# A change to a kernel

A Trainium2 kernel in raw Bass. Each change is traced through the code before it is run; then its result is given, and at the end why.

## The inputs

From the reference program:

~~~python
kernel_name = 'mk_decoder_postln_d2_seqx_r8_69ca25'
~~~

The reference program's inputs, by name, type and shape:

~~~text
x: float32 [4, 256, 256]
ctx_512: float32 [4, 256, 64]
L0_attn_w_q: float32 [256, 2048]
L0_attn_b_q: float32 [2048]
L0_attn_w_k: float32 [256, 2048]
L0_attn_b_k: float32 [2048]
L0_attn_w_v: float32 [256, 2048]
L0_attn_b_v: float32 [2048]
L0_attn_w_o: float32 [2048, 256]
L0_attn_b_o: float32 [256]
L0_xattn_Wq: float32 [64, 64]
L0_xattn_Wk: float32 [64, 64]
L0_xattn_gamma_raw: float32 []
L0_ffn_weight: float32 [256, 256]
L0_ffn_scale: float32 [256]
L0_ffn_expert_masks: float32 [32, 256, 256]
L0_ffn_router_w: float32 [32, 256]
L1_attn_Wq: float32 [256, 2048]
L1_attn_Wk: float32 [256, 512]
L1_attn_Wv: float32 [256, 512]
L1_attn_Wo: float32 [2048, 256]
L1_attn_head_scale: float32 [1, 16, 1, 1]
L1_xattn_W_k: float32 [64, 64]
L1_xattn_b_k: float32 [64]
L1_xattn_ln_gamma: float32 [256]
L1_xattn_ln_beta: float32 [256]
L1_ffn_w_router: float32 [256, 16]
L1_ffn_we1: float32 [16, 256, 128]
L1_ffn_we3: float32 [16, 256, 128]
L1_ffn_we2: float32 [16, 128, 256]
L1_ffn_ws1: float32 [256, 512]
L1_ffn_ws3: float32 [256, 512]
L1_ffn_ws2: float32 [512, 256]
~~~

## The kernel

This version passes the check below. Parts that the changes do not touch are left out, as marked.

~~~python
import concourse.bass as bass
from concourse import mybir
from contextlib import ExitStack
F32 = mybir.dt.float32
F32R = mybir.dt.float32r
BF16 = mybir.dt.bfloat16
ALU = mybir.AluOpType
ACT = mybir.ActivationFunctionType
AX = mybir.AxisListType
P = 128
B, T, D = 4, 256, 256
NT = B * T // P
KC = D // P
NTOK = B * T
HALF = NTOK // 2
BANK = 512
HEADS, DH = 16, 128
# ... lines 18 to 28 left out
class Count:
    def __init__(self, sem):
        self.sem, self.base, self.n = sem, 0, 0
    def inc(self, instruction):
        instruction.then_inc(self.sem, 1)
        self.n += 1
        return self.base + self.n
# ... lines 36 to 44 left out
def f32(ap):
    return ap.bitcast(F32)
class Chip:
    pass
def decoder(nc, a, out, upto=99):
    with ExitStack() as ctx:
        c = Chip()
        c.nc, c.a, c.out = nc, a, out
        c.sem = lambda name: ctx.enter_context(nc.semaphore(name))
        sb = lambda name, shape, dt=F32: ctx.enter_context(nc.sbuf_tensor(name, shape, dt))
        c.banks = [ctx.enter_context(nc.psum_tensor(f"bank{i}", [P, BANK], F32)) for i in range(8)]
        c.x = sb("x", [P, NT, D])
        c.xt_hi, c.xt_lo = sb("xt_hi", [P, KC, NTOK], F32R), sb("xt_lo", [P, KC, NTOK], F32R)
# ... lines 58 to 65 left out
        c.rt_hi, c.rt_lo = sb("rt_hi", [P, KC, EXPERTS0], F32R), sb("rt_lo", [P, KC, EXPERTS0], F32R)
        c.rows = sb("rows", [P, 5, D])
        c.ffn_weight, c.clipped, c.tern = sb("ffn_weight", [P, KC, D]), sb("clipped", [P, KC, D]), sb("tern", [P, KC, D], BF16)
        c.s_ffn_weight = c.sem("ffn_weight")
# ... lines 70 to 73 left out
        with AttentionWeights(c, 0) as weights:
            setup(c, weights)
            if upto >= 1:
                attention(c, 0, weights)
        with AttentionWeights(c, 1) as weights:
            if upto >= 2:
                graph_and_masked_experts(c, weights)
            if upto >= 5:
                attention(c, 1, weights)
# ... lines 83 to 86 left out
def dump(c):
    nc = c.nc
    s = c.sem("s_dump")
# ... lines 90 to 98 left out
LOW = slice(DC, 2 * DC)
def mm_stacked(nc, out, stacked, hi, lo, moving):
    for twice, start in ((hi, True), (lo, False)):
# ... lines 102 to 105 left out
def setup(c, weights):
    nc, a = c.nc, c.a
    with ExitStack() as ctx:
        sb = lambda name, shape, dt=F32: ctx.enter_context(nc.sbuf_tensor(name, shape, dt))
        ctx_nat = sb("ctx_nat", [P, NT, 2, DC])
        ctxt_hi, ctxt_lo = sb("ctxt_hi", [P, NTOK], F32R), sb("ctxt_lo", [P, NTOK], F32R)
        w_nat = sb("w_nat", [DC, 3, 2, DC])
        wt, qt = sb("wt", [P, 3, 2, DC], F32R), sb("qt", [P, NTOK], F32R)
        kt_hi, kt_lo = sb("kt_hi", [P, NTOK], F32R), sb("kt_lo", [P, NTOK], F32R)
        kv = sb("kv", [P, NT, P])
        bias_nat = sb("bias_nat", [3 * HEADS, DH])
        bk_col = sb("bk_col", [P, 1])
        r_nat = sb("r_nat", [EXPERTS0, D])
        causal_f = sb("causal_f", [P, P])
        g_raw, g_exp, g_den = sb("g_raw", [P, 1]), sb("g_exp", [P, 1]), sb("g_den", [P, 1])
        s_x, s_ctx, s_w, s_const, s_bias, s_rows = (c.sem(f"su_{n}") for n in ("x", "ctx", "w", "const", "bias", "rows"))
        s_twice = c.sem("su_twice")
        s_tr = c.sem("su_tr")
        s_hi = c.sem("su_hi")
        s_lo = c.sem("su_lo")
        bank = c.banks
        with nc.Block() as block:
# ... lines 128 to 134 stand in the diff
                sp.dma_start(r_nat[:], a["L0_ffn_router_w"]).then_inc(s_w, 16)
                for i, n in enumerate(("b_q", "b_k", "b_v")):
                    sp.dma_start(bias_nat[i * HEADS:(i + 1) * HEADS], a[f"L0_attn_{n}"].rearrange("(h d) -> h d", d=DH)).then_inc(s_w, 16)
                weights.first_loads(sp)
                sp.dma_start(causal_f[:], a["causal"]).then_inc(s_bias, 16)
                for i in range(2):
                    sp.dma_start(bk_col[i * DC:(i + 1) * DC], a["L1_xattn_b_k"].rearrange("(d o) -> d o", o=1)).then_inc(s_bias, 16)
                sp.dma_start(c.ffn_weight[:], a["L0_ffn_weight"].rearrange("(k p) i -> p k i", p=P)).then_inc(c.s_ffn_weight, 16)
                sp.dma_start(g_raw[:], a["L0_xattn_gamma_raw"].partition_broadcast(P)).then_inc(s_bias, 16)
                sp.dma_start(c.rows[:, ROW_BK, 0:DC], a["L1_xattn_b_k"].partition_broadcast(P)).then_inc(s_rows, 16)
                sp.dma_start(c.rows[:, ROW_BK, DC:P], a["L1_xattn_b_k"].partition_broadcast(P)).then_inc(s_rows, 16)
                for r, n in ((ROW_BO, "L0_attn_b_o"), (ROW_SCALE, "L0_ffn_scale"), (ROW_GAMMA, "L1_xattn_ln_gamma"), (ROW_BETA, "L1_xattn_ln_beta")):
                    sp.dma_start(c.rows[:, r], a[n].partition_broadcast(P)).then_inc(s_rows, 16)
# ... lines 148 to 156 stand in the diff
                pe.wait_ge(s_twice, 1)
                for h in range(2):
                    for t in range(4):
                        last = nc.tensor.transpose(bank[h][:, t * P:(t + 1) * P], ctx_nat[:, 4 * h + t].rearrange("p a d -> p (a d)"), c.ident[:])
                    last.then_inc(s_tr, 1)
                pe.wait_ge(s_twice, 2)
                for i in range(3):
                    nc.tensor.transpose(bank[2][:, i * DC:(i + 1) * DC], w_nat[:, i].rearrange("p a d -> p (a d)"), c.ident[0:DC, 0:DC])
                pe.wait_ge(s_w, 7 * 16)
                nc.tensor.transpose(bank[2][:, 192:192 + 3 * HEADS], bias_nat[:], c.ident[0:3 * HEADS, 0:3 * HEADS])
                for k in range(KC):
# ... lines 168 to 171 left out
                for i in range(3):
                    for h in range(2):
                        n = 2 * i + h
                        b = bank[(7, 0, 1, 2, 3, 4)[n]]
                        cols = slice(h * HALF, (h + 1) * HALF)
                        mm_stacked(nc, b[:], wt[:, i].rearrange("k a n -> k (a n)"), ctxt_hi[:, cols], ctxt_lo[:, cols], False).then_inc(s_tr, 1)
                for h in range(2):
                    for t in range(4):
                        cols = slice((4 * h + t) * P, (4 * h + t + 1) * P)
# ... lines 181 to 183 left out
                for b in range(B):
                    for h in range(2):
                        cols = slice(b * T + h * P, b * T + (h + 1) * P)
                        keys = slice(b * T, (b + 1) * T)
                        last = mm_stacked(nc, bank[(7, 0, 1, 2)[b]][:, h * T:(h + 1) * T], qt[:, cols], kt_hi[:, keys], kt_lo[:, keys], False)
                    last.then_inc(s_tr, 1)
            @block.scalar
            def _(act):
# ... lines 192 to 198 stand in the diff
                act.wait_ge(s_tr, 7)
                small = bank[2][:, 0:3 * DC].rearrange("k (i n) -> k i n", i=3)
                nc.scalar.activation(wt[:, :, 0], small, ACT.Copy)
                nc.scalar.activation(wt[:, :, 1], small, ACT.Copy)
                nc.scalar.activation(c.bias_t[:], bank[2][:, 192:192 + 3 * HEADS], ACT.Copy)
                hi.inc(nc.scalar.activation(c.rt_hi[:], bank[2][:, 256:256 + KC * EXPERTS0].rearrange("p (k e) -> p k e", k=KC), ACT.Copy))
                act.wait_ge(s_const, 16)
                nc.scalar.activation(c.ident_bf[:], c.ident[:], ACT.Copy)
                act.wait_ge(s_bias, 64)
                nc.scalar.activation(c.causal[:], causal_f[:], ACT.Copy)
                g = nc.scalar.activation(g_exp[:], g_raw[:], ACT.Exp, scale=-1.0)
                hi.inc(g)
                for i in range(3):
                    for h in range(2):
# ... lines 213 to 215 left out
                        dst = (qt, kt_hi, c.kvt_hi)[i][:, h * HALF:(h + 1) * HALF]
                        if i < 2:
                            hi.inc(nc.scalar.activation(dst, b[:], ACT.Copy))
                        else:
                            hi.inc(nc.scalar.activation(dst, b[:], ACT.Identity, bias=bk_col[:]))
                for h in range(2):
                    act.wait_ge(s_lo, 15 + h)
                    hi.inc(nc.scalar.activation(c.kv_hi[:, 4 * h:4 * h + 4], kv[:, 4 * h:4 * h + 4], ACT.Copy))
                for b in range(B):
                    act.wait_ge(s_tr, 16 + b)
                    src = bank[(7, 0, 1, 2)[b]][:].rearrange("p (h n) -> p h n", h=2)
                    nc.scalar.activation(c.sim[:, 2 * b:2 * b + 2], src, ACT.Copy, scale=1.0 / 16)
            @block.vector
            def _(dve):
                lo = Count(s_lo)
# ... lines 231 to 238 stand in the diff
                    lo.inc(nc.vector.tensor_tensor(ctxt_lo[:, cols], bank[h][:], f32(ctxt_hi[:, cols]), ALU.subtract))
                dve.wait_ge(s_hi, 7)
                small = bank[2][LOW, 0:3 * DC].rearrange("k (i n) -> k i n", i=3)
                nc.vector.tensor_tensor(wt[LOW, :, 0], small, f32(wt[LOW, :, 0]), ALU.subtract)
                lo.inc(nc.vector.tensor_tensor(wt[LOW, :, 1], small, f32(wt[LOW, :, 1]), ALU.subtract))
                lo.inc(nc.vector.tensor_tensor(c.rt_lo[:], bank[2][:, 256:256 + KC * EXPERTS0].rearrange("p (k e) -> p k e", k=KC),
                                               f32(c.rt_hi[:]), ALU.subtract))
                for i in range(3):
                    for h in range(2):
# ... lines 248 to 250 left out
                        cols = slice(h * HALF, (h + 1) * HALF)
                        if i == 0:
                            lo.inc(nc.vector.tensor_tensor(qt[LOW, cols], b[LOW], f32(qt[LOW, cols]), ALU.subtract))
                        elif i == 1:
                            lo.inc(nc.vector.tensor_tensor(kt_lo[:, cols], b[:], f32(kt_hi[:, cols]), ALU.subtract))
                        else:
                            lo.inc(nc.vector.scalar_tensor_tensor(c.kvt_lo[:, cols], b[:], bk_col[:], f32(c.kvt_hi[:, cols]), ALU.add, ALU.subtract))
                dve.wait_ge(s_rows, 6 * 16)
                for h in range(2):
                    dve.wait_ge(s_tr, 14 + h)
                    lo.inc(nc.vector.tensor_tensor(kv[:, 4 * h:4 * h + 4], bank[5 + h][:].rearrange("p (t n) -> p t n", t=4),
                                                   c.rows[:, ROW_BK, 0:P].unsqueeze(1).broadcast_to([P, 4, P]), ALU.add))
                for h in range(2):
                    dve.wait_ge(s_hi, 15 + h)
                    lo.inc(nc.vector.tensor_tensor(c.kv_lo[:, 4 * h:4 * h + 4], kv[:, 4 * h:4 * h + 4], f32(c.kv_hi[:, 4 * h:4 * h + 4]), ALU.subtract))
                dve.wait_ge(s_hi, 8)
                n = lo.inc(nc.vector.tensor_scalar(g_den[:], g_exp[:], 1.0, None, ALU.add))
                dve.wait_ge(s_lo, n)
                n = lo.inc(nc.vector.reciprocal(c.gamma[:], g_den[:]))
                dve.wait_ge(s_lo, n)
                lo.inc(nc.vector.tensor_scalar(c.one_less[:], c.gamma[:], -1.0, 2.0, ALU.mult, ALU.add))
                nc.vector.tensor_scalar(c.quarter[:], c.gamma[:], 0.25, None, ALU.mult)
            @block.gpsimd
            def _(pool):
                nc.gpsimd.memset(c.half_neg[:], -0.5)
                nc.gpsimd.memset(c.one[:], 1.0)
                pool.wait_ge(s_ctx, 16)
                nc.gpsimd.tensor_copy(ctx_nat[:, :, 1], ctx_nat[:, :, 0]).then_inc(s_twice, 1)
                pool.wait_ge(s_w, 7 * 16)
                nc.gpsimd.tensor_copy(w_nat[:, :, 1], w_nat[:, :, 0]).then_inc(s_twice, 1)
                pool.drain()
                weights.first_splits(pool)
class AttentionWeights:
    def __init__(self, c, layer):
        self.c, self.layer, self.rope = c, layer, layer == 1
        names = [f"L0_attn_w_{n}" for n in "qkvo"] if not self.rope else [f"L1_attn_W{n}" for n in "qkvo"]
        self.dram = {n: c.a[name].rearrange("(k p) n -> p k n", p=P) for n, name in zip("qkv", names)}
        self.dram["o"] = c.a[names[3]].rearrange("(h d) n -> d h n", d=DH)
        self.KVC = DH if self.rope else GROUP * DH
        self.KH = self.KVC // DH
        self.width = {"q": GROUP * DH, "k": self.KVC, "v": self.KVC, "o": GROUP}
    def __enter__(self):
        self.memory = ExitStack()
        sb = lambda name, shape, dt=F32: self.memory.enter_context(self.c.nc.sbuf_tensor(f"a{self.layer}_{name}", shape, dt))
        S = lambda name: self.c.sem(f"a{self.layer}_{name}")
        shape = {n: [P, KC, self.width[n]] for n in "qkv"} | {"o": [DH, GROUP, D]}
        self.raw = {n: sb(f"raw_{n}", shape[n]) for n in "qkvo"}
        self.hi = {n: sb(f"w{n}_hi", shape[n], F32R) for n in "qkvo"}
        self.lo = {n: sb(f"w{n}_lo", shape[n], F32R) for n in "qkvo"}
        self.s_raw = {n: S(f"raw_{n}") for n in "qkvo"}
        self.s_split_proj, self.s_split_v, self.s_split_o = S("split_proj"), S("split_v"), S("split_o")
        self.own = Count(S("pool"))
        if self.rope:
            self.cos, self.sin, self.scale_row = sb("cos", [P, T]), sb("sin", [P, T]), sb("scale_row", [P, HEADS])
            self.s_table = S("table")
# ... lines 306 to 309 left out
    def units(self, h):
        if self.rope and h % GROUP:
# ... lines 312 to 317 left out
    def first_loads(self, sp):
        for n in "kqvo":
            self.load(sp, n, 0)
        if self.rope:
# ... lines 322 to 325 left out
    def split(self, pool, parts, done):
        nc = self.c.nc
        for hi, lo, raw in parts:
            n = self.own.inc(nc.gpsimd.tensor_tensor(hi, raw, self.c.one[:].unsqueeze(1).broadcast_to(list(raw.shape)), ALU.mult))
        pool.wait_ge(self.own.sem, n)
        for hi, lo, raw in parts:
            last = nc.gpsimd.tensor_tensor(lo, raw, f32(hi), ALU.subtract)
        last.then_inc(done, 1)
    def split_proj(self, pool, g, h):
        parts = []
        for n, heads in (("k", self.KH), ("q", GROUP)):
            if (n, 0) in self.units(h):
                pool.wait_ge(self.s_raw[n], (g + h // GROUP) * 16 + 16)
                s = slice((h % heads) * DH, (h % heads + 1) * DH)
                parts.append((self.hi[n][:, :, s], self.lo[n][:, :, s], self.raw[n][:, :, s]))
        self.split(pool, parts, self.s_split_proj)
    def split_all(self, pool, n, g, done):
        pool.wait_ge(self.s_raw[n], g * 16 + 16)
        self.split(pool, [(self.hi[n][:], self.lo[n][:], self.raw[n][:])], done)
# ... lines 345 to 350 stand in the diff
    nc, a = c.nc, c.a
    rope = layer == 1
    KVC, KH, units = weights.KVC, weights.KH, weights.units
    s_raw, s_split_proj, s_split_v, s_split_o = weights.s_raw, weights.s_split_proj, weights.s_split_v, weights.s_split_o
    PROJ_TO = [sum(len(units(i)) for i in range(h)) for h in range(GROUP + 1)]
    PROJ = PROJ_TO[-1]
    VU = 2 if rope else NT
    OU = NT // 2
    RING = 3
# ... lines 360 to 365 left out
    first["v"], first["o"] = n, n + VU
    U = n + VU + OU
    assert U % RING == 0
    BEFORE = U - first["proj", GROUP]
    def number(g, step, u):
        return g * U + (BEFORE + first[step] + u)
    def ring_bank(step, u):
        return c.banks[5 + (BEFORE + first[step] + u) % RING]
    def taken(g, step, u):
        return number(g, step, u) + (RING + 1)
    with ExitStack() as ctx:
        sb = lambda name, shape, dt=F32: ctx.enter_context(nc.sbuf_tensor(f"a{layer}_{name}", shape, dt))
        queries, keys, vals = sb("queries", [DH, NTOK]), sb("keys", [DH, NTOK]), sb("vals", [P, NT, KVC])
# ... lines 379 to 384 left out
        if rope:
            cos, sin, scale_row, s_table = weights.cos, weights.sin, weights.scale_row, weights.s_table
            along, across = (sb(n, [P, 2, HALF]) for n in ("along", "across"))
        else:
            doubled = [weights.raw[n][:].rearrange("p k n -> p (k n)") for n in "qk"]
            similar = [c.sim[:, 4 * half:4 * half + 4].rearrange("p t n -> p (t n)") for half in range(2)]
            work = [sb(f"work{i}", [P, T]) for i in range(2)]
            top8 = sb("top8", [P, 8])
        S = lambda name: c.sem(f"a{layer}_{name}")
        s_proj, s_v, s_pv, s_o = S("proj"), S("v"), S("pv"), S("o")
# ... lines 395 to 400 stand in the diff
        s_pt, s_pt_free = S("pt"), S("pt_free")
        if not rope:
            s_tanh, s_kept, s_kept_t = S("tanh"), S("kept"), S("kept_t")
        s_residual = S("residual")
        s_dve = S("dve")
        def scores_bank(b, q):
            return (0, b * P, P) if q == 0 else (1 + b // 2, (b % 2) * T, T)
        def proj_index(g, h, u):
            return (g + h // GROUP) * PROJ + (PROJ_TO[h % GROUP] + u)
        with nc.Block() as block:
            @block.sync
            def _(sp):
                with sp.Fori(0, GROUPS - 1) as g:
                    sp.wait_ge(s_split_v, g + 1)
                    weights.load(sp, "v", g + 1)
                    sp.wait_ge(s_split_proj, g * GROUP + GROUP)
                    weights.load(sp, "q", g + 1)
                    weights.load(sp, "k", g + 1)
                    sp.wait_ge(s_split_o, g + 1)
                    weights.load(sp, "o", g + 1)
            @block.gpsimd
            def _(pool):
                pool.sem_inc(s_ot_lo, 2)
                def split_proj(g, h):
                    pool.wait_ge(s_proj, proj_index(g, h, len(units(h))))
                    weights.split_proj(pool, g, h)
                def split_v(g):
                    pool.wait_ge(s_v, g * VU + VU)
                    weights.split_all(pool, "v", g, s_split_v)
                def split_o(g):
                    pool.wait_ge(s_o, g * OU + OU)
                    weights.split_all(pool, "o", g, s_split_o)
                def rotate(g, h):
                    for u, (what, half) in enumerate(units(h) if rope else ()):
                        dst = (queries if what == "q" else keys)[:, half * HALF:(half + 1) * HALF]
                        pool.wait_ge(s_taken, taken(g, ("proj", h), u))
                        nc.gpsimd.tensor_tensor(dst, along[:, u % 2], across[:, u % 2], ALU.add).then_inc(s_rope, 1)
                def low(g, h):
                    for half in range(2):
                        pool.wait_ge(s_ot_hi, g * (2 * GROUP) + (2 * h + half + 1))
                        cols = slice(half * HALF, (half + 1) * HALF)
                        nc.gpsimd.tensor_tensor(ot_lo[:, h, cols], attended[:, cols], f32(ot_hi[:, h, cols]), ALU.subtract).then_inc(s_ot_lo, 1)
                def turn(g, more):
# ... lines 444 to 454 left out
                        split_proj(g, 5)
                        rotate(g, 4)
                    low(g, 2)
                    if more:
                        split_o(g)
                        rotate(g, 5)
# ... lines 461 to 466 stand in the diff
                    nc.gpsimd.tensor_tensor(c.x[:], c.x[:], c.rows[:, ROW_BO].unsqueeze(1).broadcast_to([P, NT, D]), ALU.add).then_inc(s_residual, 1)
                    pool.wait_ge(c.s_ffn_weight, 16)
                    nc.gpsimd.tensor_scalar(c.clipped[:], c.ffn_weight[:], 2.0, 1.0, ALU.mult, ALU.min)
                    pool.drain()
                    nc.gpsimd.tensor_scalar(c.ffn_weight[:], c.clipped[:], -1.0, 12582912.0, ALU.max, ALU.add)
                    pool.drain()
                    nc.gpsimd.tensor_scalar(c.tern[:], c.ffn_weight[:], -12582912.0, None, ALU.add)
                with pool.Fori(0, GROUPS - 1) as g:
                    weights.own.enter(g, GROUP + KH + 2)
                    turn(g, True)
                weights.own.leave(GROUPS - 1)
                turn(GROUPS - 1, False)
            @block.tensor
            def _(pe):
                pe.sem_inc(s_proj, PROJ)
                pe.sem_inc(s_v, VU)
                pe.sem_inc(s_o, OU)
                def claim(g, step, u):
                    pe.wait_ge(s_taken, number(g, step, u) + 1)
                    return ring_bank(step, u)
                def proj(g, h, part):
# ... lines 488 to 490 left out
                    for u in part:
                        what, half = units(h)[u]
                        bank = claim(g, ("proj", h), u)
                        hi, lo = weights.hi[what], weights.lo[what]
                        s = (h % (GROUP if what == "q" else KH)) * DH
                        cols = slice(half * HALF, (half + 1) * HALF)
                        for k in range(KC):
                            last = mm3(nc, bank[:], hi[:, k, s:s + DH], lo[:, k, s:s + DH], c.xt_hi[:, k, cols], c.xt_lo[:, k, cols], k == 0, k == KC - 1)
                        last.then_inc(s_proj, 1)
                def values(g):
                    pe.wait_ge(s_split_v, g + 2)
                    per = NT // VU
                    for u in range(VU):
                        bank = claim(g, "v", u)
                        for i in range(per):
                            t = u * per + i
                            cols = slice(t * P, (t + 1) * P)
                            for k in range(KC):
                                last = mm3(nc, bank[:, i * KVC:(i + 1) * KVC], c.xt_hi[:, k, cols], c.xt_lo[:, k, cols], weights.hi["v"][:, k], weights.lo["v"][:, k],
                                           k == 0, k == KC - 1)
                        last.then_inc(s_v, 1)
                def scores(g, h):
                    if rope:
                        pe.wait_ge(s_rope, proj_index(g, h, len(units(h))))
                    elif h > 1:
                        pe.wait_ge(s_taken, taken(g, ("proj", h), len(units(h)) - 1))
                    else:
                        pe.wait_ge(s_taken, taken(g, ("proj", GROUP + 1), len(units(h)) - 1) - U)
                    pe.wait_ge(s_exp, g * (GROUP * NT) + (h + 1) * NT)
                    for q in range(2):
                        for b in range(B):
                            i, at, width = scores_bank(b, q)
                            out = c.banks[i][:, at:at + width]
                            rows = slice(b * T + q * P, b * T + (q + 1) * P)
                            nc.tensor.matmul(out, queries[:, rows], keys[:, b * T:b * T + width], start=True, stop=False)
# ... lines 526 to 541 left out
                def pv(g, h):
                    if h == 0:
                        pe.wait_ge(s_taken, taken(g, "v", VU - 1) - U)
                    for half in range(2):
                        bank = claim(g, ("pv", h), half)
                        for i in range(2):
# ... lines 548 to 550 left out
                            s = slice((h % KH) * DH, (h % KH + 1) * DH)
                            out = bank[:, i * T:(i + 1) * T]
                            nc.tensor.matmul(out, vals[:, 2 * b, s], probs_t[:, at:at + T], start=True, stop=False)
                            last = nc.tensor.matmul(out[:, P:], vals[:, 2 * b + 1, s], probs_t[:, at + T:at + T + P], start=False, stop=True)
                        last.then_inc(s_pv, 1)
                def output(g):
                    pe.wait_ge(s_split_o, g + 1)
                    pe.wait_ge(s_ot_lo, g * (2 * GROUP) + (2 * GROUP + 2))
                    for u in range(OU):
                        bank = claim(g, "o", u)
                        for i in range(2):
                            cols = slice((2 * u + i) * P, (2 * u + i + 1) * P)
                            for h in range(GROUP):
                                last = mm3(nc, bank[:, i * D:(i + 1) * D], ot_hi[:, h, cols], ot_lo[:, h, cols], weights.hi["o"][:, h], weights.lo["o"][:, h],
                                           h == 0, h == GROUP - 1)
                        last.then_inc(s_o, 1)
                def last_output(g, units, heads):
# ... lines 568 to 572 left out
                    for u in units:
                        if 0 in heads:
                            nc.tensor.matmul(c.banks[u][:], c.ident_bf[:], c.zero[:].broadcast_to([P, BANK]), start=True, stop=False)
                        for i in range(2):
                            cols = slice((2 * u + i) * P, (2 * u + i + 1) * P)
                            for h in heads:
                                last = mm3(nc, c.banks[u][:, i * D:(i + 1) * D], ot_hi[:, h, cols], ot_lo[:, h, cols], weights.hi["o"][:, h], weights.lo["o"][:, h],
# ... lines 580 to 582 left out
                def kept_transposes(g):
                    pe.wait_ge(s_kept, 1)
                    pe.wait_ge(s_taken, taken(g, ("pv", GROUP - 1), 1))
# ... lines 586 to 590 left out
                def turn(g, more):
                    for h in range(1, GROUP + 1):
# ... lines 593 to 595 left out
                        early = 0 if rope or not count else count - 1
# ... lines 597 to 604 left out
                    if more:
                        values(g)
                        output(g)
                    else:
                        last_output(g, range(0, 3), range(2, 3))
                        if not rope:
# ... lines 611 to 616 left out
                values(-1)
# ... lines 618 to 621 left out
            def _(act):
                act.sem_inc(s_exp, NT)
                act.sem_inc(s_pt_free, 2)
                def exps(g, h):
                    for q in range(2):
                        for b in range(B):
# ... lines 628 to 631 left out
                            nc.scalar.activation(probs[h % 2][:, i, at:at + width], c.banks[i][:, at:at + width], ACT.Exp, bias=neg_peak[:, n:n + 1],
                                                 scale=SCALE, accum_out=row_sum[:, h % 2, n:n + 1]).then_inc(s_exp, 1)
                def pt(g, h):
                    for i in range(3):
                        act.wait_ge(s_pt, g * (3 * GROUP) + (3 * h + i + 1))
                        nc.scalar.activation(probs_t[:, i * BANK:(i + 1) * BANK], c.banks[3 + (3 * h + i) % 2][:], ACT.Copy).then_inc(s_pt_free, 1)
                def pv(g, h):
                    for half in range(2):
# ... lines 640 to 642 left out
                        act.sem_inc(s_seen, 1)
                        dst, src = attended[:, half * HALF:(half + 1) * HALF], ring_bank(("pv", h), half)[:]
                        if rope:
                            last = nc.scalar.activation(dst, src, ACT.Copy, scale=scale_row[:, bass.ds(g * GROUP + h, 1)])
                        else:
                            last = nc.scalar.activation(dst, src, ACT.Identity, bias=c.bias_t[:, bass.ds(g * GROUP + (h + 2 * HEADS), 1)])
                        last.then_inc(s_attended, 1)
                    for half in range(2):
                        act.wait_ge(s_attended, g * (2 * GROUP) + (2 * h + half + 1))
                        cols = slice(half * HALF, (half + 1) * HALF)
                        nc.scalar.activation(ot_hi[:, h, cols], attended[:, cols], ACT.Copy).then_inc(s_ot_hi, 1)
# ... lines 654 to 657 left out
                def turn(g, more):
                    for h in range(1, GROUP + 1):
                        if more or h < GROUP - 1:
                            exps(g, h)
                        pt(g, h - 1)
                        if not more and h == GROUP - 1:
                            exps(g, h)
                        pv(g, h - 1)
                        if not more and not rope and h == 1:
                            tanhs()
# ... lines 668 to 673 stand in the diff
            @block.vector
            def _(dve):
                own = Count(s_dve)
                dve.sem_inc(s_taken, RING)
                def proj(g, h, u):
                    n = proj_index(g, h, u)
                    what, half = units(h)[u]
                    cols = slice(half * HALF, (half + 1) * HALF)
                    bank = ring_bank(("proj", h), u)
                    dve.wait_ge(s_proj, n + (PROJ + 1))
                    if rope:
# ... lines 685 to 692 left out
                        last.then_inc(s_taken, 1)
                    else:
                        head = g * GROUP + (h + (0 if what == "q" else HEADS))
                        nc.vector.tensor_scalar((queries if what == "q" else keys)[:, cols], bank[:], c.bias_t[:, bass.ds(head, 1)], None,
                                                ALU.add).then_inc(s_taken, 1)
                def values(g, u):
                    per = NT // VU
                    dve.wait_ge(s_v, g * VU + (2 * VU + u + 1))
                    nc.vector.tensor_copy(vals[:, u * per:(u + 1) * per].rearrange("p t n -> p (t n)"), ring_bank("v", u)[:]).then_inc(s_taken, 1)
                def rows_of(i):
                    return (0, B) if i == 0 else (B + 2 * (i - 1), 2)
                def peaks(g, h):
                    for i in range(3):
                        dve.wait_ge(s_scores, g * (3 * GROUP) + (3 * h + i + 1))
                        n, rows = rows_of(i)
                        done = own.inc(nc.vector.tensor_reduce(peak[:, n:n + rows], c.banks[i][:].rearrange("p (r k) -> p r k", r=rows), AX.X, ALU.max))
                        dve.wait_ge(s_dve, done)
                        nc.vector.tensor_scalar(neg_peak[:, n:n + rows], peak[:, n:n + rows], -SCALE, None, ALU.mult).then_inc(s_peak, 1)
                def norm(g, h, i):
                    n, rows = rows_of(i)
                    dve.wait_ge(s_exp, g * (GROUP * NT) + ((h + 1) * NT + n + rows))
                    done = own.inc(nc.vector.reciprocal(row_inv[:, h % 2, n:n + rows], row_sum[:, h % 2, n:n + rows]))
                    dve.wait_ge(s_dve, done)
                    width = BANK // rows
                    for r in range(rows):
# ... lines 718 to 720 left out
                def pv(g, h):
                    dve.wait_ge(s_taken, number(g, ("pv", h), 0) + RING)
                    for half in range(2):
                        dve.wait_ge(s_attended, g * (2 * GROUP) + (2 * h + half + 1))
                        dve.sem_inc(s_taken, 1)
                def output(g, u, bank):
                    dve.wait_ge(s_o, g * OU + (OU + u + 1))
                    rows = c.x[:, 2 * u:2 * u + 2].rearrange("p t n -> p (t n)")
                    nc.vector.tensor_tensor(rows, rows, bank[:], ALU.add).then_inc(s_taken, 1)
                def skip(g, step, count):
                    dve.wait_ge(s_taken, number(g, step, 0) + RING)
                    dve.sem_inc(s_taken, count)
                ROUNDS = -(-KEEP // 8)
                def threshold(tile, begin, end):
                    if rope:
# ... lines 736 to 759 left out
                def symmetric():
                    for b in range(B):
                        dve.wait_ge(s_kept_t, b + 1)
                        rows = c.sim[:, 2 * b:2 * b + 2].rearrange("p t n -> p (t n)")
                        nc.vector.tensor_tensor(rows, rows, c.banks[4 + b][:], ALU.add)
                def turn(g, more):
                    for h in range(1, GROUP + 1):
# ... lines 767 to 782 left out
                        elif not rope:
                            keep([2 * g])
                        pv(g, h - 1)
                        if not more and not rope and h == 2:
                            keep([t for t in range(NT) if t != 2 * g])
                    if not more and not rope:
                        symmetric()
                    if more:
                        for u in range(VU):
                            values(g, u)
                            threshold(g * 2 + 1, u, u + 1)
                    for u in range(OU):
                        output(g, u, ring_bank("o", u) if more else c.banks[u])
                        if more:
                            threshold(g * 2 + 1, VU + u * 3, VU + u * 3 + 3)
                if rope:
                    dve.wait_ge(s_table, 48)
                for u in range(len(units(GROUP))):
                    proj(-1, GROUP, u)
                peaks(-1, GROUP)
                skip(-1, ("pv", GROUP - 2), 2)
                for u in range(len(units(GROUP + 1))):
                    proj(-1, GROUP + 1, u)
# ... lines 806 to 813 stand in the diff
                    norm(-1, GROUP, i)
                if not rope:
                    dve.wait_ge(s_residual, 1)
                per_turn = GROUP * 6
                with dve.Fori(0, GROUPS - 1) as g:
                    own.enter(g, per_turn)
                    turn(g, True)
                own.leave(GROUPS - 1)
                turn(GROUPS - 1, False)
class Norm:
    def __init__(self, c, name, sb):
# ... lines 825 to 827 left out
        self.s_var, self.s_rstd = c.sem(f"{name}_var"), c.sem(f"{name}_rstd")
# ... lines 829 to 835 left out
    def root(self, pool, half, eps=EPS, factor=None):
        part = slice(HALF_TILES[half].start, HALF_TILES[half].stop)
# ... lines 838 to 850 left out
    def apply(self, dve, half, s_done):
        self.wait(dve, half)
        for t in HALF_TILES[half]:
            x = self.c.x[:, t]
            self.nc.vector.tensor_scalar(x, x, self.mv[:, t, 0:1], self.rstd[:, t:t + 1], ALU.subtract, ALU.mult).then_inc(s_done, 1)
class Transposed:
    def __init__(self, c, name):
        self.c, self.nc = c, c.nc
        self.s_tr, self.s_hi, self.s_lo = (c.sem(f"{name}_{n}") for n in ("tr", "hi", "lo"))
        self.order = [(h, k) for h in range(2) for k in range(KC)]
# ... lines 861 to 866 left out
    def act(self, act):
        for n, (h, k) in enumerate(self.order):
            act.wait_ge(self.s_tr, n + 1)
            self.nc.scalar.activation(self.c.xt_hi[:, k, h * HALF:(h + 1) * HALF], self.c.banks[4 + n][:], ACT.Copy).then_inc(self.s_hi, 1)
    def dve(self, dve):
        for n, (h, k) in enumerate(self.order):
            dve.wait_ge(self.s_hi, n + 1)
            cols = slice(h * HALF, (h + 1) * HALF)
            self.nc.vector.tensor_tensor(self.c.xt_lo[:, k, cols], self.c.banks[4 + n][:], f32(self.c.xt_hi[:, k, cols]), ALU.subtract).then_inc(self.s_lo, 1)
    def wait(self, pe, half=1):
        pe.wait_ge(self.s_lo, KC * (half + 1))
def route(c, out, w_hi, w_lo, experts):
    for t in range(NT):
        cols = slice(t * P, (t + 1) * P)
        for k in range(KC):
            last = mm3(c.nc, out[:, t * experts:(t + 1) * experts], c.xt_hi[:, k, cols], c.xt_lo[:, k, cols], w_hi[:, k], w_lo[:, k], k == 0, k == KC - 1)
    return last
def graph_and_masked_experts(c, weights):
    nc, a = c.nc, c.a
    PAIRS = EXPERTS0 // 2
    RING = 4
    with ExitStack() as ctx:
        sb = lambda name, shape, dt=F32: ctx.enter_context(nc.sbuf_tensor(f"b_{name}", shape, dt))
# ... lines 890 to 895 left out
        raw = [sb(f"raw{i}", [P, 2, KC, D]) for i in range(2)]
        masked = [sb(f"masked{i}", [P, 2, KC, D], BF16) for i in range(2)]
        w = [sb(f"w{i}", [P, KC, 2 * D], F32R) for i in range(2)]
        acc = [sb(f"acc{i}", [P, NT, D]) for i in range(2)]
        S = lambda name: c.sem(f"b_{name}")
        s_numbers, s_raw = S("numbers"), [S(f"raw{i}") for i in range(2)]
        s_norm2, s_norm3, s_sum = S("norm2"), S("norm3"), S("sum")
        s_logits, s_above, s_likely, s_acc0 = S("logits"), S("above"), S("likely"), S("acc0")
        s_masked, s_turned, s_w = S("masked"), S("turned"), S("w")
        s_out, s_used = S("out"), S("used")
        def summed(engine, queue, half):
            part = slice(HALF_TILES[half].start, HALF_TILES[half].stop)
            engine.tensor_tensor(acc[0][:, part], acc[0][:, part], acc[1][:, part], ALU.add)
            queue.drain()
            wide = c.rows[:, ROW_SCALE].unsqueeze(1).broadcast_to([P, NT // 2, D])
            return engine.tensor_tensor(acc[0][:, part], acc[0][:, part], wide, ALU.mult)
        with nc.Block() as block:
            @block.sync
            def _(sp):
                sp.dma_start(numbers[:], a["numbers"]).then_inc(s_numbers, 16)
                weights.first_loads(sp)
# ... lines 917 to 925 left out
            def _(pool):
                pool.sem_inc(s_masked, 2)
# ... lines 928 to 932 left out
                def mask(i, j):
                    pair = i * 2 + j
                    pool.wait_ge(s_raw[j], i * 32 + 32)
                    pool.wait_ge(s_turned, pair + 1)
                    wide = c.tern[:].unsqueeze(1).broadcast_to([P, 2, KC, D])
                    nc.gpsimd.tensor_tensor(masked[j][:], raw[j][:], wide, ALU.mult).then_inc(s_masked, 1)
                with pool.Fori(0, PAIRS // 2) as i:
# ... lines 940 to 945 stand in the diff
            @block.tensor
            def _(pe):
                pe.sem_inc(s_turned, 2)
                pe.sem_inc(s_out, 2 * NT)
                turned2.pe(pe, s_norm2, 4)
                turned2.wait(pe)
                route(c, c.banks[0], c.rt_hi, c.rt_lo, EXPERTS0).then_inc(s_logits, 1)
                def turn(i, j):
                    pair = i * 2 + j
                    pe.wait_ge(s_masked, pair + 3)
                    pe.wait_ge(s_w, pair + 1)
                    bank = c.banks[6 + j][:].bitcast(BF16)
                    for k in range(KC):
                        for e in range(2):
                            for o in range(KC):
# ... lines 961 to 963 left out
                def products(i, j):
                    pair = i * 2 + j
                    pe.wait_ge(s_w, pair + 3)
                    for t in range(NT):
                        pe.wait_ge(s_used, i * (2 * NT) + (j * NT + t + 1))
                        out = c.banks[t % RING][:]
                        cols = slice(t * P, (t + 1) * P)
                        for k in range(KC):
                            nc.tensor.matmul(out, c.xt_hi[:, k, cols], w[j][:, k], start=k == 0, stop=False)
                            last = nc.tensor.matmul(out, c.xt_lo[:, k, cols], w[j][:, k], start=False, stop=k == KC - 1)
# ... lines 974 to 987 left out
            def _(act):
                act.sem_inc(s_w, 2)
# ... lines 990 to 992 left out
                def weights(i, j):
# ... lines 994 to 996 left out
                    nc.scalar.activation(w[j][:].rearrange("p k n -> p (k n)"), c.banks[6 + j][:].bitcast(BF16), ACT.Copy).then_inc(s_w, 1)
                with act.Fori(0, PAIRS // 2) as i:
                    weights(i, 0)
                    weights(i, 1)
                turned3.act(act)
            @block.vector
            def _(dve):
                dve.sem_inc(s_used, RING)
                rows = lambda t: c.x[:, t]
                for half in range(2):
                    norm1.moments(dve, rows, half)
                for half in range(2):
# ... lines 1009 to 1012 left out
                    norm2.moments(dve, rows, half)
# ... lines 1014 to 1021 left out
                nc.vector.tensor_tensor(above[:], logits, wide(top), ALU.subtract).then_inc(s_above, 1)
# ... lines 1023 to 1042 left out
                def add(i, j):
                    for t in range(NT):
                        dve.wait_ge(s_out, i * (2 * NT) + (2 * NT + j * NT + t + 1))
                        for e in range(2):
                            g = flat[:, bass.ds(i * 4 + (t * EXPERTS0 + 2 * j + e), 1)]
                            last = nc.vector.scalar_tensor_tensor(acc[e][:, t], c.banks[t % RING][:, e * D:(e + 1) * D], g, acc[e][:, t], ALU.mult, ALU.add)
# ... lines 1049 to 1054 left out
                for half in range(2):
                    part = slice(HALF_TILES[half].start, HALF_TILES[half].stop)
# ... lines 1057 to 1062 left out
                    norm3.moments(dve, rows, half)
# ... lines 1064 to 1066 left out
def cross_and_experts(c):
# ... lines 1068 to 1070 left out
    with ExitStack() as ctx:
        sb = lambda name, shape, dt=F32: ctx.enter_context(nc.sbuf_tensor(f"d_{name}", shape, dt))
# ... lines 1073 to 1077 left out
        wr, wr_hi, wr_lo = sb("wr", [P, KC, EXPERTS1]), sb("wr_hi", [P, KC, EXPERTS1], F32R), sb("wr_lo", [P, KC, EXPERTS1], F32R)
# ... lines 1079 to 1084 left out
        w_hi, w_lo = ([sb(f"w_{n}{i}", [P, 3, D], F32R) for i in range(2)] for n in ("hi", "lo"))
        silu, act_full = sb("silu", [P, 2, HALF]), [sb(f"h{i}", [HID, NTOK]) for i in range(2)]
        h_hi, h_lo = ([sb(f"h_{n}{i}", [HID, NTOK], F32R) for i in range(2)] for n in ("hi", "lo"))
        S = lambda name: c.sem(f"d_{name}")
        s_wr, s_wr_hi, s_wr_lo = S("wr"), S("wr_hi"), S("wr_lo")
        s_norm4, s_ot, s_ot_hi, s_ot_lo = S("norm4"), S("ot"), S("ot_hi"), S("ot_lo")
        s_sim, s_peak, s_exp, s_norm5 = S("sim"), S("peak"), S("exp"), S("norm5")
        s_scored = S("scored")
        s_logits, s_above, s_likely = S("logits"), S("above"), S("likely")
        s_raw_up, s_raw_down = ([S(f"raw_{n}{i}") for i in range(2)] for n in ("up", "down"))
        s_split_up, s_split_down, s_pool = S("split_up"), S("split_down"), S("pool")
        s_up, s_silu, s_h, s_h_hi, s_h_lo = S("up"), S("silu"), S("h"), S("h_hi"), S("h_lo")
        s_out, s_used, s_norm6, s_store = S("out"), S("used"), S("norm6"), S("store")
        with nc.Block() as block:
            @block.sync
            def _(sp):
                sp.dma_start(wr[:], a["L1_ffn_w_router"].rearrange("(k p) e -> p k e", p=P)).then_inc(s_wr, 16)
                def load(j, done, first, third, second):
                    sp.wait_ge(s_split_up, done)
                    sp.dma_start(raw[j][:, 0].rearrange("p (k n) -> p k n", k=KC), first).then_inc(s_raw_up[j], 16)
                    sp.dma_start(raw[j][:, 1].rearrange("p (k n) -> p k n", k=KC), third).then_inc(s_raw_up[j], 16)
# ... lines 1106 to 1112 left out
                for e in range(EXPERTS1, PIECES):
                    cols = slice((e - EXPERTS1) * HID, (e - EXPERTS1 + 1) * HID)
# ... lines 1115 to 1120 left out
            def _(pool):
                own = Count(s_pool)
                pool.sem_inc(s_split_up, 2)
                pool.sem_inc(s_split_down, 2)
# ... lines 1125 to 1128 left out
                def split(j, part, done):
                    width = part.stop - part.start
                    n = own.inc(nc.gpsimd.tensor_tensor(w_hi[j][:, part], raw[j][:, part], c.one[:].unsqueeze(1).broadcast_to([P, width, D]), ALU.mult))
                    pool.wait_ge(s_pool, n)
                    nc.gpsimd.tensor_tensor(w_lo[j][:, part], raw[j][:, part], f32(w_hi[j][:, part]), ALU.subtract).then_inc(done, 1)
                def split_up(i, j):
                    pool.wait_ge(s_raw_up[j], i * 32 + 32)
                    pool.wait_ge(s_up, i * 8 + (4 * j + 4))
                    split(j, slice(0, 2), s_split_up)
                def split_down(i, j):
                    pool.wait_ge(s_raw_down[j], i * 16 + 16)
                    pool.wait_ge(s_out, i * (2 * OUT) + (j + 1) * OUT)
                    split(j, slice(2, 3), s_split_down)
                def low(i, j):
                    for half in range(2):
                        pool.wait_ge(s_h_hi, i * 4 + (2 * j + half + 1))
                        cols = slice(half * HALF, (half + 1) * HALF)
                        nc.gpsimd.tensor_tensor(h_lo[j][:, cols], act_full[j][:, cols], f32(h_hi[j][:, cols]), ALU.subtract).then_inc(s_h_lo, 1)
# ... lines 1147 to 1162 left out
            def _(pe):
                pe.sem_inc(s_out, 2 * OUT)
                pe.sem_inc(s_up, 8)
                turned4.pe(pe, s_norm4, 4)
                for b in range(B):
                    turned4.wait(pe, b // 2)
                    rows = slice(b * T, (b + 1) * T)
                    for k in range(KC):
                        last = mm3(nc, c.banks[b // 2][:, (b % 2) * T:(b % 2 + 1) * T], c.kv_hi[:, 2 * b + k], c.kv_lo[:, 2 * b + k],
                                   c.xt_hi[:, k, rows], c.xt_lo[:, k, rows], k == 0, k == KC - 1)
                    if b % 2:
                        last.then_inc(s_ot, 1)
                for b in range(B):
# ... lines 1176 to 1180 left out
                    for i in range(2):
                        rows = slice(b * T + i * P, b * T + (i + 1) * P)
# ... lines 1183 to 1221 left out
            def _(act):
                act.wait_ge(s_wr, 16)
                nc.scalar.activation(wr_hi[:], wr[:], ACT.Copy).then_inc(s_wr_hi, 1)
                turned4.act(act)
                for h in range(2):
                    act.wait_ge(s_ot, h + 1)
                    nc.scalar.activation(ot[:, h * HALF:(h + 1) * HALF], c.banks[h][:], ACT.Copy).then_inc(s_ot_hi, 1)
                for t in range(NT):
                    act.wait_ge(s_peak, t // 4 + 1)
                    nc.scalar.activation(probs[:, t], scores[:, t], ACT.Exp, bias=peak[:, t:t + 1], accum_out=row_sum[:, t:t + 1]).then_inc(s_exp, 1)
# ... lines 1232 to 1234 left out
                def hidden(i, j):
                    for half in range(2):
# ... lines 1237 to 1241 left out
                        nc.scalar.activation(h_hi[j][:, cols], act_full[j][:, cols], ACT.Copy).then_inc(s_h_hi, 1)
# ... lines 1243 to 1247 left out
            def _(dve):
                dve.sem_inc(s_h, 2)
                dve.sem_inc(s_used, OUT)
                rows = lambda t: c.x[:, t]
# ... lines 1252 to 1254 left out
                nc.vector.tensor_tensor(wr_lo[:], wr[:], f32(wr_hi[:]), ALU.subtract).then_inc(s_wr_lo, 1)
# ... lines 1256 to 1258 left out
                for h in range(2):
                    dve.wait_ge(s_ot_hi, h + 1)
                    cols = slice(h * HALF, (h + 1) * HALF)
                    nc.vector.tensor_tensor(ot[LOW, cols], c.banks[h][LOW], f32(ot[LOW, cols]), ALU.subtract).then_inc(s_ot_lo, 1)
# ... lines 1263 to 1299 left out
                nc.vector.tensor_tensor(above[:], logits[:], wide(best[:, :, 0:1]), ALU.subtract).then_inc(s_above, 1)
# ... lines 1301 to 1381 left out
~~~

## The check

Each version is built for the chip and then run in the instruction-level simulator with its race detector on. The run must end, and the outputs must be finite and agree with the reference within bounds. A version can fail by a data race, a semaphore race, a deadlock, NaN or inf, wrong values, a read of memory that it has not written, or a refusal by the build. The simulator fills memory that was never written with NaN and refuses most reads of bytes that still belong to an earlier tile. The race detector takes semaphore waits and drains, with what follows from them, as order. Queue order serves between TensorE's matmuls and transposes, except in the row-tile case below; on another engine it does not order a compute instruction's write after an earlier compute instruction's read, whatever the distance. It also counts as data races, when nothing orders them, two engines on one PSUM bank and 32-partition quadrant, reads included; two matmuls from different row tiles of one tiling mode into one bank and quadrant; and two Pool instructions in which different Q7 cores both read or both write the same 16 partitions, the cores being counted from each operand's start partition. A wait on an engine's compute instruction covers its earlier compute instructions. Most reads of SBUF or PSUM bytes last written under another tensor's name are refused, padding included.

## Change 1, to the kernel above

~~~diff
--- before.py
+++ after.py
@@ -128,7 +128,8 @@
             @block.sync
             def _(sp):
                 sp.dma_start(c.ident[:], a["ident"]).then_inc(s_const, 16)
-                sp.dma_start(c.x[:], a["x"].rearrange("b (t p) d -> p (b t) d", p=P)).then_inc(s_x, 16)
+                for h in range(2):
+                    sp.dma_start(c.x[:, 4 * h:4 * h + 4], a["x"][2 * h:2 * h + 2].rearrange("b (t p) d -> p (b t) d", p=P)).then_inc(s_x, 16)
                 sp.dma_start(ctx_nat[:, :, 0], a["ctx_512"].rearrange("b (t p) d -> p (b t) d", p=P)).then_inc(s_ctx, 16)
                 for i, n in enumerate(("L0_xattn_Wq", "L0_xattn_Wk", "L1_xattn_W_k")):
                     sp.dma_start(w_nat[:, i, 0], a[n]).then_inc(s_w, 16)
@@ -148,9 +149,9 @@
             @block.tensor
             def _(pe):
                 pe.wait_ge(s_const, 16)
-                pe.wait_ge(s_x, 16)
-                for k in range(KC):
-                    for h in range(2):
+                for h in range(2):
+                    pe.wait_ge(s_x, 16 * h + 16)
+                    for k in range(KC):
                         for t in range(4):
                             last = nc.tensor.transpose(bank[3 + 2 * k + h][:, t * P:(t + 1) * P], c.x[:, 4 * h + t, k * P:(k + 1) * P], c.ident[:])
                         last.then_inc(s_tr, 1)
@@ -192,7 +193,8 @@
                 hi = Count(s_hi)
                 for n in range(4):
                     act.wait_ge(s_tr, 1 + n)
-                    hi.inc(nc.scalar.activation(c.xt_hi[:, n // 2, (n % 2) * HALF:(n % 2 + 1) * HALF], bank[3 + n][:], ACT.Copy))
+                    k, h = n % 2, n // 2
+                    hi.inc(nc.scalar.activation(c.xt_hi[:, k, h * HALF:(h + 1) * HALF], bank[3 + 2 * k + h][:], ACT.Copy))
                 for h in range(2):
                     act.wait_ge(s_tr, h + 5)
                     hi.inc(nc.scalar.activation(ctxt_hi[:, h * HALF:(h + 1) * HALF], bank[h][:], ACT.Copy))
@@ -231,8 +233,9 @@
                 nc.vector.memset(c.zero[:], 0.0)
                 for n in range(4):
                     dve.wait_ge(s_hi, 1 + n)
-                    cols = slice((n % 2) * HALF, (n % 2 + 1) * HALF)
-                    lo.inc(nc.vector.tensor_tensor(c.xt_lo[:, n // 2, cols], bank[3 + n][:], f32(c.xt_hi[:, n // 2, cols]), ALU.subtract))
+                    k, h = n % 2, n // 2
+                    cols = slice(h * HALF, (h + 1) * HALF)
+                    lo.inc(nc.vector.tensor_tensor(c.xt_lo[:, k, cols], bank[3 + 2 * k + h][:], f32(c.xt_hi[:, k, cols]), ALU.subtract))
                 for h in range(2):
                     dve.wait_ge(s_hi, h + 5)
                     cols = slice(h * HALF, (h + 1) * HALF)
@@ -345,6 +348,7 @@
     def first_splits(self, pool):
         for h in range(GROUP, GROUP + 2):
             self.split_proj(pool, -1, h)
+    def second_splits(self, pool):
         self.split_all(pool, "v", 0, self.s_split_v)
         self.split_proj(pool, -1, GROUP + 2)
 def attention(c, layer, weights):
@@ -395,6 +399,7 @@
         s_taken = S("taken")
         s_attended = S("attended")
         s_ot_hi, s_ot_lo = S("ot_hi"), S("ot_lo")
+        s_vals = S("vals")
         s_seen = S("seen")
         s_rope = S("rope")
         s_scores, s_peak, s_exp, s_norm = S("scores"), S("peak"), S("exp"), S("norm")
@@ -461,6 +466,8 @@
                     low(g, 3)
                     if more:
                         split_proj(g, 6)
+                if not rope:
+                    weights.second_splits(pool)
                 rotate(-1, 4)
                 rotate(-1, 5)
                 if not rope:
@@ -668,6 +675,9 @@
                 if rope:
                     act.wait_ge(s_table, 48)
                 exps(-1, GROUP)
+                for u in range(VU):
+                    act.wait_ge(s_v, VU + u + 1)
+                    nc.scalar.activation(vals[:, u * NT // VU:(u + 1) * NT // VU].rearrange("p t n -> p (t n)"), ring_bank("v", u)[:], ACT.Copy).then_inc(s_vals, 1)
                 with act.Fori(0, GROUPS - 1) as g:
                     turn(g, True)
                 turn(GROUPS - 1, False)
@@ -806,8 +816,10 @@
                     threshold(NT - 1, 2 * u, 2 * u + 2)
                 skip(-1, ("pv", GROUP - 1), 2)
                 search = 2 * GROUP
+                dve.wait_ge(s_taken, number(-1, "v", 0) + RING)
                 for u in range(VU):
-                    values(-1, u)
+                    dve.wait_ge(s_vals, u + 1)
+                    dve.sem_inc(s_taken, 1)
                     threshold(NT - 1, search + 3 * u // 2, search + 3 * (u + 1) // 2)
                 skip(-1, "o", OU)
                 for i in range(3):
@@ -940,6 +952,7 @@
                     mask(i, 0)
                     mask(i, 1)
                 weights.first_splits(pool)
+                weights.second_splits(pool)
                 pool.wait_ge(s_used, RING + (PAIRS - 1) * NT + NT // 2)
                 summed(nc.gpsimd, pool, 0).then_inc(s_sum, 1)
                 norm3.roots(pool)
~~~

### Trace

1. The diff, hunk by hunk.
 - sync in `setup`: one load of `c.x` becomes two, tiles 0..3 and 4..7, both with `then_inc(s_x, 16)`.
 - tensor: `pe.wait_ge(s_x, 16)` becomes `pe.wait_ge(s_x, 16 * h + 16)` inside `for h`; the h and k loops swap.
 - scalar: `xt_hi` from `bank[3 + 2 * k + h]`, with k = n % 2, h = n // 2.
 - vector: `xt_lo` by the same indices.
 - `first_splits` is cut; `second_splits` holds the v split and the projection split GROUP + 2.
 - `attention`: a new semaphore `s_vals`.
 - gpsimd in `attention`: `second_splits` before `rotate(-1, 4)` when not rope.
 - scalar in `attention`: VU copies from the ring banks into `vals`, each incrementing `s_vals`.
 - vector in `attention`: `values(-1, u)` gives way to a wait on `s_vals` and `sem_inc(s_taken, 1)`.
 - gpsimd in `graph_and_masked_experts`: `second_splits` directly after `first_splits`.

2. Shapes of the new loads. For h = 0, `a["x"][0:2]` is [2, 256, D] and rearranges to [128, 4, 256]; the destination `c.x[:, 0:4]` is [128, 4, 256]. For h = 1, batches 2..3 go to tiles 4..7. Together they cover all eight tiles once, with disjoint bytes. The shapes agree.

3. Waits on `s_x`. Does `s_x >= 16` prove that tiles 0..3 have landed? The sync queue issues `sp.dma_start(c.x[:, 0:4], ...).then_inc(s_x, 16)` and directly after it `sp.dma_start(c.x[:, 4:8], ...).then_inc(s_x, 16)`. No wait stands between them, so both are in flight on one semaphore. The total is 32. The PE wait for h = 0 is 16, half of it. The Trainium skill's DMA page states that the count of 16 is made up of increments from engines that finish independently, that two DMAs in flight sharing a semaphore can fill an earlier wait with the later one's increments, and that one semaphore per in-flight slot is needed. For example, 9 increments of the first and 7 of the second meet 16 with part of the first load missing. Issue order on the sync queue is not completion order. So the wait at 16 can be met by different increments, and the transposes of `c.x[:, 0..3]` can read bytes not yet written.

4. Do other lines close this? Before the wait PE has only `pe.wait_ge(s_const, 16)`, which belongs to the `ident` load, another DMA. It orders nothing about `c.x`. The wait for h = 1 is 32, the full total, but the h = 0 transposes have been issued by then.

5. Does the unchanged code use partial counts of DMAs in flight together? `s_w` gets three weights, one router and three biases, 7 loads, and is waited at 7 * 16. `s_bias` gets causal, two `bk_col` and `g_raw`, 4 loads, and is waited at 64. `s_rows` gets 2 + 4 loads and is waited at 96. `s_raw[n]` is waited at g * 16 + 16, and the reload for g + 1 follows `sp.wait_ge(s_split_v, g + 1)` or its like, behind the split that consumed the earlier load. Each printed wait is a full count of what may be in flight. The new wait at 16 out of 32 stands apart.

6. Transposes after the swap. The first `s_tr` increment comes after h 0, k 0 into bank 3; the second after h 0, k 1 into bank 5; the third after h 1, k 0 into bank 4; the fourth after h 1, k 1 into bank 6. ACT with n = 0..3 reads banks 3, 5, 4, 6 and writes (k, h) = (0,0), (1,0), (0,1), (1,1). DVE waits `s_hi` 1 + n and uses the same banks and columns. The values match and the counts remain 4.

7. Does the moved split lose a count? `split` uses `self.own.inc`, so the numbers run on from `first_splits`; in layer 0 the second part runs before `pool.Fori`, so the total before `own.enter` is as before. `split_all("v", 0)` waits `s_raw["v"]` 16, fed by `weights.first_loads(sp)` in setup. PE `values` for g = -1 waits `s_split_v` >= 1, now met in the attention block, with no printed Pool wait in front of it except inside the functions themselves. `c.one` was written in setup. The new neighbour `rotate(-1, 4)` does nothing when not rope. Whether `doubled`, a view of raw q and k, is touched by DVE this early lies in left-out lines 736 to 759.

8. Do the copies of `vals` on ACT have order? ACT waits `s_v` VU + u + 1, matching PE's initial `sem_inc(s_v, VU)` plus u + 1. `ring_bank("v", u)` does not depend on g. ScalarE may read PSUM and write SBUF. For NT = VU = 8 the slice at u = 3 is tile 3; with VU = 2 and u = 1 it is tiles 4..7. This agrees with `per`.

9. Releasing the ring. DVE waits `number(-1, "v", 0) + RING`, then `s_vals` u + 1, then adds 1. After the last step, `s_taken` is number(-1, "v", 0) + 3 + VU. PE's `pv(g, 0)` at g = 0 waits `taken(0, "v", VU - 1) - U`, which is number(-1, "v", 0) + VU - 1 + 4, the same value. Order from the ACT write to the PE read runs through `s_vals` and DVE. The bank is free for PE only after ACT has read it.

10. Could the ACT copies stall for ever? They come after `exps(-1, GROUP)`, and the v projection needs ring slots that DVE frees before this point. The printed lines show no wait of PE's `values(-1)` on a later ACT instruction. The PE order between lines 616 and 621 is left out, so this is only open in part.

11. Weighing. The ring handover, bank mapping and split move hold on the printed lines. The fault in step 3 is in the first block, met by the first real wait of PE, and present on every schedule as a wait that different increments can satisfy. The data race on `c.x` tiles 0..3 is its consequence. The forecast is a semaphore race on `s_x`, with a data race as second choice.

Verdict before the run: it fails with a semaphore race (chance of passing: 10 in 100).

### Result

The version failed with a semaphore race.

~~~text
SemaphoreRace: PE (I-82) waits for semaphore $109 su_x >= 16, which can be met by SP (I-53) (incremented it to 16) and also by SP (I-54) (incremented it to 32): on hardware the wait may pass after either.
~~~

## Trying a fix

Step 3 found this: I-53 and I-54 are the two `c.x` loads, and I-82 is the h = 0 wait at 16 of 32. A repair needs a semaphore per load, keeping both in flight. No other printed wait takes a partial DMA count.

~~~diff
--- before.py
+++ after.py
@@ -120,4 +120,5 @@
         g_raw, g_exp, g_den = sb("g_raw", [P, 1]), sb("g_exp", [P, 1]), sb("g_den", [P, 1])
         s_x, s_ctx, s_w, s_const, s_bias, s_rows = (c.sem(f"su_{n}") for n in ("x", "ctx", "w", "const", "bias", "rows"))
+        s_halves = (s_x, c.sem("su_x1"))
         s_twice = c.sem("su_twice")
         s_tr = c.sem("su_tr")
@@ -130,5 +131,5 @@
                 sp.dma_start(c.ident[:], a["ident"]).then_inc(s_const, 16)
                 for h in range(2):
-                    sp.dma_start(c.x[:, 4 * h:4 * h + 4], a["x"][2 * h:2 * h + 2].rearrange("b (t p) d -> p (b t) d", p=P)).then_inc(s_x, 16)
+                    sp.dma_start(c.x[:, 4 * h:4 * h + 4], a["x"][2 * h:2 * h + 2].rearrange("b (t p) d -> p (b t) d", p=P)).then_inc(s_halves[h], 16)
                 sp.dma_start(ctx_nat[:, :, 0], a["ctx_512"].rearrange("b (t p) d -> p (b t) d", p=P)).then_inc(s_ctx, 16)
                 for i, n in enumerate(("L0_xattn_Wq", "L0_xattn_Wk", "L1_xattn_W_k")):
@@ -151,5 +152,5 @@
                 pe.wait_ge(s_const, 16)
                 for h in range(2):
-                    pe.wait_ge(s_x, 16 * h + 16)
+                    pe.wait_ge(s_halves[h], 16)
                     for k in range(KC):
                         for t in range(4):
~~~

Each half now has its own semaphore, and its wait at 16 is that load's full count, so the other load cannot meet it. The patch takes one more semaphore, which likely fits. The remaining risk is a second fault behind the first, in the `vals` handover or the moved Pool splits, whose order rests partly on left-out lines. The printed counts agree, so a pass is likely. Chance of passing: 80 in 100.

The patched version passed the check.

The pass confirms that the two-semaphore wait removes the semaphore race and that one more semaphore fits; the patched version was not run on a chip. The patch cures the fault: each wait is the full count of its own load, both loads stay in flight, and no part of the change is given up. The doubts over the `vals` handover and the moved splits brought no failure under the check, though no run tested those hunks alone. A semaphore per load is not the only repair, as the try has it: a wait for `s_x` at 32 before the first transpose would also ask for a full count with both loads in flight, but the h = 0 transposes would then wait for both halves.

## Why change 1 failed

The Trainium skill's DMA page decides it: the engines of one DMA finish independently and each adds its own share, so a partial count over two loads in flight does not show which bytes have landed. Before the change a single load fed `s_x`, and 16 was its full count. The page reports stale partitions on trn2 from this pattern; such harm in this kernel was not run.

The trace in hindsight. Step 3 decided it, and its sample of 9 and 7 increments does sum to 16. The bank order 3, 5, 4, 6 in step 6 recounts correctly, as does number(-1, "v", 0) + 3 + VU in step 9.

One clause of step 10 is false: it says the ring slots for the v projection are freed before the ACT copies. In layer 0, VU is 8 and RING is 3, so from u = 3 on `claim` waits for a slot that DVE frees only after `s_vals`, that is, after the ACT copy of unit u - 3. That copy stands earlier in the ACT queue than the copy of unit u, so this alone makes no deadlock. Step 11 calls the wait on `s_x` "the first real wait of PE", but `pe.wait_ge(s_const, 16)` stands before it.

Step 7 left open whether `doubled` is touched early, and step 10 left open the tensor order around `values(-1)`; both rested on left-out lines. The patched version keeps those parts of the change, so under the check neither doubt becomes a fault. The data race that step 11 names as a consequence was not reported by the message, and the same repair removes its ground.

To carry over. When DMAs that can be in flight together add to one semaphore, check that every wait on it asks for the full count of all of them, or give those that are waited for separately their own semaphores. An increment that a wait does not count is safe where it is ordered after that wait, or after the increments that the wait counted.
